# A change to a kernel

A Trainium2 kernel in Tile for eight cores. Each change is traced through the code before it is run; then its result is given, and at the end why.

## The inputs

From the reference program:

~~~python
kernel_name = 'mk_seq_preln_d1_jaxref_r4_206d28'
~~~

The reference program's inputs, by name, type and shape, before any split over the cores:

~~~text
L0_attn_x: bfloat16 [8, 1024, 256]
L0_attn_Wqkv: bfloat16 [256, 768]
L0_attn_Wo: bfloat16 [256, 256]
L0_attn_bo: bfloat16 [256]
L0_ffn_cn_w1: bfloat16 [256, 256]
L0_ffn_cn_b1: bfloat16 [256]
L0_ffn_cn_w2: bfloat16 [256, 128]
L0_ffn_cn_b2: bfloat16 [128]
L0_ffn_cn_w3: bfloat16 [128, 64]
L0_ffn_cn_b3: bfloat16 [64]
L0_ffn_cn_w4: bfloat16 [64, 1]
L0_ffn_cn_b4: bfloat16 [1]
L0_ffn_gc_w1: bfloat16 [256, 128]
L0_ffn_gc_b1: bfloat16 [128]
L0_ffn_gc_w2: bfloat16 [128, 64]
L0_ffn_gc_b2: bfloat16 [64]
L0_ffn_gc_w3: bfloat16 [64, 1]
L0_ffn_gc_b3: bfloat16 [1]
L0_ffn_adaptive_range: bfloat16 [1]
~~~

## The kernel

This version passes the check below.

~~~python
from contextlib import ExitStack
import ml_dtypes
import numpy as np
from concourse import bass, mybir
from concourse.libnrt import get_dma_mask_from_physical, logical_to_physical_core_id, PhysicalAddress
BF = mybir.dt.bfloat16
F32 = mybir.dt.float32
ACT = mybir.ActivationFunctionType
ALU = mybir.AluOpType
T, C, H, D = 1024, 256, 16, 16
G = 4
EPS = 1e-5
def input_shard_spec():
    return {"L0_attn_x": (("core_a", "core_b", "hbm"), None, None)}
def _constants():
    half = D // 2
    inv = 1.0 / 10000.0 ** (np.arange(half, dtype=np.float64) / half)
    ang = np.arange(T, dtype=np.float64)[None, :] * inv[:, None]
    cos = np.repeat(np.cos(ang), 2, axis=0)
    sin = np.repeat(np.sin(ang), 2, axis=0)
    sin[0::2] *= -1.0
    trig = np.tile(np.concatenate([cos, sin], axis=0), (4, 1))
    bf = ml_dtypes.bfloat16
    return trig.astype(bf), np.eye(128).astype(bf)
def kernel(tc, ins, outs):
    nc = tc.nc
    out = outs[0]
    trig_np, eye_np = _constants()
    trig_d = nc.inline_tensor(trig_np, name="c_trig")
    eye_d = nc.inline_tensor(eye_np, name="c_eye")
    I = {k.replace("L0_", ""): v for k, v in ins.items()}
    with (
        tc.sbuf_pool(name="const", bufs=1) as cp,
        tc.sbuf_pool(name="work", bufs=3) as wp,
        tc.psum_pool(name="ps", bufs=1) as pp,
        ExitStack() as stack,
    ):
        sp = stack.enter_context(tc.psum_pool(name="scores", bufs=3))
        nc.scalar.preload_act_table_set("natural_log_exp_and_others")
        xv = I["attn_x"][0].rearrange("(t p) c -> p t c", p=128)
        x = cp.tile([128, 8, C], BF, name="x")
        nc.sync.dma_start(out=x[:, 0:4, :], in_=xv[:, 0:4, :])
        wqkv = cp.tile([128, 2, 768], BF, name="wqkv")
        nc.scalar.dma_start(out=wqkv[:], in_=I["attn_Wqkv"][:, :].rearrange("(k p) n -> p k n", p=128))
        eye = cp.tile([128, 128], BF, name="eye")
        nc.sync.dma_start(out=eye[:], in_=eye_d[:, :])
        trig = cp.tile([128, T], BF, name="trig")
        nc.scalar.dma_start(out=trig[:], in_=trig_d[:, :])
        nc.sync.dma_start(out=x[:, 4:8, :], in_=xv[:, 4:8, :])
        def load(key, shape, view):
            t = cp.tile(shape, BF, name="w_" + key)
            nc.sync.dma_start(out=t[:], in_=view)
            return t
        wo = load("wo", [128, 2, C], I["attn_Wo"][:, :].rearrange("(k p) n -> p k n", p=128))
        w1 = load("w1", [128, 2, C], I["ffn_cn_w1"][:, :].rearrange("(k p) n -> p k n", p=128))
        w2 = load("w2", [128, 2, 128], I["ffn_cn_w2"][:, :].rearrange("(k p) n -> p k n", p=128))
        w3 = load("w3", [128, 64], I["ffn_cn_w3"][:, :])
        w4 = cp.tile([128, 2], BF, name="w4")
        nc.gpsimd.memset(w4[:], 0.0)
        b3 = cp.tile([128, 1], BF, name="b3")
        for j in range(2):
            nc.sync.dma_start(out=w4[64 * j : 64 * j + 64, j : j + 1], in_=I["ffn_cn_w4"][:, :])
            nc.sync.dma_start(
                out=b3[64 * j : 64 * j + 64, :], in_=I["ffn_cn_b3"][:].rearrange("(p o) -> p o", o=1)
            )
        b1 = load("b1", [128, 2], I["ffn_cn_b1"][:].rearrange("(k p) -> p k", p=128))
        b2 = load("b2", [128, 1], I["ffn_cn_b2"][:].rearrange("(p o) -> p o", o=1))
        b4 = load("b4", [128, 1], I["ffn_cn_b4"][:].partition_broadcast(128))
        g1 = load("g1", [128, 2, 128], I["ffn_gc_w1"][:, :].rearrange("(k p) n -> p k n", p=128))
        g2 = load("g2", [128, 64], I["ffn_gc_w2"][:, :])
        g3 = load("g3", [64, 1], I["ffn_gc_w3"][:, :])
        gb1 = load("gb1", [128, 1], I["ffn_gc_b1"][:].rearrange("(p o) -> p o", o=1))
        gb2 = load("gb2", [64, 1], I["ffn_gc_b2"][:].rearrange("(p o) -> p o", o=1))
        gb3 = load("gb3", [128, 1], I["ffn_gc_b3"][:].partition_broadcast(128))
        ar = load("ar", [128, 1], I["ffn_adaptive_range"][:].partition_broadcast(128))
        bo = load("bo", [128, C], I["attn_bo"][:].partition_broadcast(128))
        wq = cp.tile([128, 2, H, 32], BF, name="wq")
        wk = cp.tile([128, 2, H, 32], BF, name="wk")
        V = cp.tile([128, 8, H, 32], BF, name="V")
        xn = cp.tile([128, 8, C], BF, name="xn")
        xnT = cp.tile([128, 2, T], BF, name="xnT")
        Qa = cp.tile([128, G, T], BF, name="Qa")
        Ka = cp.tile([128, G, T], BF, name="Ka")
        Kr = cp.tile([128, G, T], BF, name="Kr")
        On = cp.tile([128, 8, C], BF, name="On")
        recs = cp.tile([128, 8, H], F32, name="recs")
        OT = cp.tile([128, 2, T], BF, name="OT")
        xb = cp.tile([128, 8, C], F32, name="xb")
        x1 = cp.tile([128, 8, C], F32, name="x1")
        x0 = cp.tile([128, 8, C], BF, name="x0")
        x0T = cp.tile([128, 2, T], BF, name="x0T")
        j0 = cp.tile([128, 8, C], BF, name="j0")
        n0 = cp.tile([128, 8, C], BF, name="n0")
        AB = cp.tile([128, 8, 2 * C], BF, name="AB")
        warm = cp.tile([128, 512], BF, name="warm")
        one = cp.tile([128, 1], BF, name="one")
        nc.gpsimd.memset(one[:], 1.0)
        ones = cp.tile([128, 1], BF, name="ones")
        nc.gpsimd.memset(ones[:], 1.0 / T)
        eps = cp.tile([128, 1], F32, name="eps")
        nc.gpsimd.memset(eps[:], EPS)
        tri = cp.tile([128, 2, 128], BF, name="tri")
        nc.gpsimd.memset(tri[:], 1.0)
        nc.gpsimd.affine_select(
            tri[:], tri[:], pattern=[[0, 2], [1, 128]], compare_op=ALU.is_ge, fill=0.0, base=0, channel_multiplier=-1
        )
        vcopy = nc.vector.tensor_copy
        def ln_stats(src, t0, n):
            mv = wp.tile([128, n, 2], F32, name="bnmv", bufs=3)
            for i in range(n):
                st = wp.tile([128, 6], F32, name="bnst", bufs=3)
                nc.vector.bn_stats(st[:], src[:, t0 + i, :])
                nc.vector.bn_aggr(mv[:, i, :], st[:])
            return mv
        def ln_apply(src, dst, t0, n, mv):
            r = wp.tile([128, n], F32, name="rstd", bufs=3)
            nc.scalar.activation(r[:], mv[:, :, 1], ACT.Ln, bias=eps[:])
            nc.scalar.activation(r[:], r[:], ACT.Exp, scale=-0.5)
            for i in range(n):
                nc.vector.tensor_scalar(
                    dst[:, t0 + i, :], src[:, t0 + i, :], mv[:, i, 0:1], r[:, i : i + 1], ALU.subtract, ALU.mult
                )
        misc_from = [(pp, "misc", 1)]
        I32 = mybir.dt.int32
        def ln_newton(src, dst, t0, n, mv, between={}):
            u = wp.tile([128, n], F32, name="nv", bufs=3)
            nc.vector.tensor_scalar(u[:], mv[:, :, 1], EPS, 0.5, ALU.add, ALU.mult)
            y = wp.tile([128, n], F32, name="ny", bufs=3)
            nc.vector.tensor_scalar(y[:].bitcast(I32), u[:].bitcast(I32), 1, None, ALU.logical_shift_right)
            nc.vector.tensor_scalar(y[:].bitcast(I32), y[:].bitcast(I32), -1, 0x5F3759DF - (1 << 22), ALU.mult, ALU.add)
            t = wp.tile([128, n], F32, name="nt", bufs=3)
            for it in range(2):
                nc.vector.tensor_tensor(t[:], y[:], y[:], ALU.mult)
                if it + 1 in between:
                    between[it + 1]()
                nc.vector.tensor_tensor(t[:], t[:], u[:], ALU.mult)
                nc.vector.scalar_tensor_tensor(y[:], t[:], 1.5, y[:], ALU.subtract, ALU.mult)
            for i in range(n):
                nc.vector.tensor_scalar(
                    dst[:, t0 + i, :], src[:, t0 + i, :], mv[:, i, 0:1], y[:, i : i + 1], ALU.subtract, ALU.mult
                )
        def misc(shape, dt, name):
            pool, tag, bufs = misc_from[0]
            return pool.tile(shape, dt, name=name, tag=tag, bufs=bufs)
        def transposes(src, dstT, t0, n, eng):
            ps = misc([128, 2, n, 128], BF, "tp")
            for i in range(n):
                for k in range(2):
                    nc.tensor.transpose(ps[:, k, i, :], src[:, t0 + i, k * 128 : (k + 1) * 128], eye[:])
            eng(dstT[:, :, t0 * 128 : (t0 + n) * 128], ps[:].rearrange("p k a b -> p k (a b)"))
        def project(w, dst, g, qt, ps):
            sl = slice(qt * 512, (qt + 1) * 512)
            for k in range(2):
                nc.tensor.matmul(
                    ps, w[:, k, 4 * g : 4 * g + 4, :].rearrange("p h d -> p (h d)"), xnT[:, k, sl],
                    start=(k == 0), stop=(k == 1),
                )
            nc.vector.tensor_tensor(dst[:, g, sl], ps, trig[:, sl], ALU.mult)
        swap = [i ^ 16 for i in range(32)]
        def rotate_k(g, c0, w):
            ks = wp.tile([128, 512], BF, name="ks", bufs=2)
            nc.vector.stream_shuffle(ks[:, 0:w], Ka[:, g, c0 : c0 + w], mask=swap)
            nc.vector.tensor_tensor(Kr[:, g, c0 : c0 + w], Ka[:, g, c0 : c0 + w], ks[:, 0:w], ALU.add)
        def project_k(g, qt, ps):
            project(wk, Ka, g, qt, ps)
            rotate_k(g, qt * 512, 512)
        def values(t, n, ps, eng):
            for j in range(n):
                for k in range(2):
                    nc.tensor.matmul(
                        ps[:, j, :], xnT[:, k, (t + j) * 128 : (t + j + 1) * 128], wqkv[:, k, 512:768],
                        start=(k == 0), stop=(k == 1),
                    )
            eng(V[:, t : t + n, :, 0:16], ps.rearrange("p j (h d) -> p j h d", d=16))
        def f_q(g, qt):
            return lambda: project(wq, Qa, g, qt, misc([128, 512], F32, "qp")[:])
        def f_k(g, qt):
            return lambda: project_k(g, qt, misc([128, 512], F32, "kp")[:])
        def f_v(t):
            return lambda: values(t, 2, misc([128, 2, C], F32, "vp")[:], vcopy)
        def units(qt):
            d = 4 * qt
            u = [[(kb, 0, 512, 0)] for kb in range(d)]
            return u + [[(d, 0, 512, 0)], [(d + 1, 128, 384, 0), (d + 3, 384, 128, 384)], [(d + 2, 256, 256, 0)]]
        order = [(0, 0), (1, 0), (0, 1), (1, 1), (2, 0), (3, 0), (2, 1), (3, 1)]
        steps = [(g, qt, u, i) for g, qt in order for i, u in enumerate(units(qt))]
        Ps, Os, osbs = {}, {}, {}
        def scores(s, pair):
            g, qt, unit, _ = steps[s]
            S = sp.tile([128, 2, 512], F32, name="S", tag="S", bufs=3)
            P = wp.tile([128, 2, 512], BF, name="P", bufs=8)
            Ps[s, pair] = P
            for kb, c0, w, off in unit:
                for j in range(2):
                    r = 32 * (2 * pair + j)
                    nc.tensor.matmul(
                        S[:, j, off : off + w],
                        Kr[r : r + 32, g, kb * 128 : (kb + 1) * 128],
                        Qa[r : r + 32, g, qt * 512 + c0 : qt * 512 + 512],
                        start=True, stop=True, skip_group_check=True,
                    )
            width = sum(u[2] for u in unit)
            nc.scalar.activation(P[:, :, 0:width], S[:, :, 0:width], ACT.Exp, scale=D**-0.5)
            for kb, c0, w, off in unit:
                if kb >= 4 * qt and s >= len(steps) - 2:
                    blk = P[:, :, off : off + 128]
                    nc.vector.tensor_tensor(blk, blk, tri[:], ALU.mult)
                elif kb >= 4 * qt:
                    blk = P[:, :, off : off + 128]
                    nc.gpsimd.affine_select(
                        blk, blk, pattern=[[0, 2], [1, 128]], compare_op=ALU.is_ge, fill=0.0,
                        base=0, channel_multiplier=-1,
                    )
        def weighted(s):
            g, qt, unit, i = steps[s]
            if i == 0:
                Os[g, qt] = pp.tile([128, 512], F32, name="O", tag="O", bufs=1)
            O = Os[g, qt]
            n = len(units(qt))
            for kb, c0, w, off in unit:
                for pair in range(2):
                    P = Ps[s, pair]
                    for j in range(2):
                        h = 2 * pair + j
                        nc.tensor.matmul(
                            O[32 * h : 32 * h + 32, c0:512], V[:, kb, 4 * g + h, :], P[:, j, off : off + w],
                            start=(i == 0), stop=(i == n - 1), skip_group_check=True,
                            tile_position=(0, 32 * h),
                        )
            return i == n - 1
        def normalize(g, t, osb, n):
            ps = misc([128, n, 4, 32], BF, "ot")
            for i in range(n):
                nc.tensor.transpose(
                    ps[:, i, :, :].rearrange("p h d -> p (h d)"), osb[:, i * 128 : (i + 1) * 128], eye[:]
                )
            rec = recs[:, t : t + n, 4 * g : 4 * g + 4].unsqueeze(3)
            nc.vector.reciprocal(rec, ps[:, :, :, 16:17])
            nc.vector.tensor_tensor(
                On[:, t : t + n, 64 * g : 64 * g + 64].rearrange("p t (h d) -> p t h d", d=16),
                ps[:, :, :, 0:16], rec.to_broadcast([128, n, 4, 16]), ALU.mult,
            )
        def flip(k, t, n, eng):
            ps = misc([128, n, 128], BF, "flip")
            for i in range(n):
                nc.tensor.transpose(ps[:, i, :], On[:, t + i, k * 128 : (k + 1) * 128], eye[:])
            eng(OT[:, k, t * 128 : (t + n) * 128], ps[:].rearrange("p a b -> p (a b)"))
        def finish_group(g, qt):
            osbs[g, qt] = wp.tile([128, 512], BF, name="osb", bufs=2)
            vcopy(osbs[g, qt][:], Os[g, qt][:])
        def out_proj(t, ks, dst):
            ps = misc([128, 2, C], F32, "yp")
            for j in range(2):
                for k in ks:
                    nc.tensor.matmul(
                        ps[:, j, :], OT[:, k, (t + j) * 128 : (t + j + 1) * 128], wo[:, k, :],
                        start=(k == ks[0]), stop=(k == ks[-1]),
                    )
            nc.vector.tensor_tensor(dst[:, t : t + 2, :], ps[:], xb[:, t : t + 2, :], ALU.add)
        def twist(t):
            q = [x0[:, t : t + 2, 64 * m : 64 * m + 64] for m in range(4)]
            z = [j0[:, t : t + 2, 64 * m : 64 * m + 64] for m in range(4)]
            nc.gpsimd.tensor_copy(z[0], q[2])
            nc.gpsimd.tensor_scalar(z[1], q[3], -1.0, None, ALU.mult)
            nc.gpsimd.tensor_scalar(z[2], q[0], -1.0, None, ALU.mult)
            nc.gpsimd.tensor_copy(z[3], q[1])
            nc.vector.tensor_scalar(n0[:, t : t + 2, :], x0[:, t : t + 2, :], -1.0, None, ALU.mult)
        def f_ab(t, eng):
            def go():
                ps = misc([128, 2 * C], F32, "abp")
                for k in range(2):
                    nc.tensor.matmul(
                        ps[:], x0T[:, k, t * 128 : (t + 1) * 128], wAB[:, k, :], start=(k == 0), stop=(k == 1)
                    )
                eng(AB[:, t, :], ps[:])
            return go
        gparts = [cp.tile([128, 2], F32, name=f"gs{i}") for i in range(2)]
        th0 = cp.tile([128, 4], F32, name="th0")
        def gsum(t0):
            ps = misc([128, 2], F32, "gm")
            for t in range(t0, t0 + 4):
                for k in range(2):
                    nc.tensor.matmul(
                        ps[:, k : k + 1], x0[:, t, k * 128 : (k + 1) * 128], ones[:],
                        start=(t == t0 and k == 0), stop=(t == t0 + 3), skip_group_check=True,
                    )
            nc.vector.tensor_copy(gparts[t0 // 4][:], ps[:])
        mvs = {}
        def first_half():
            def stats(t):
                out_proj(t, [0, 1], x1)
                mvs[t] = ln_stats(x1, t, 2)
            def apply(t):
                ln_apply(x1, x0, t, 2, mvs[t])
                twist(t)
            return stats, apply
        for dst, off, copy in ((wk, 256, nc.gpsimd.tensor_copy), (wq, 0, nc.gpsimd.tensor_copy)):
            src = wqkv[:, :, off : off + 256]
            for k in range(2):
                copy(dst[:, k, :, 0:16], src[:, k, :].rearrange("p (h d) -> p h d", d=16))
                s5 = src[:, k, :].rearrange("p (h i two) -> p h i two", i=8, two=2)
                d5 = dst[:, k, :, 16:32].rearrange("p h (i two) -> p h i two", two=2)
                copy(d5[:, :, :, 0], s5[:, :, :, 1])
                copy(d5[:, :, :, 1], s5[:, :, :, 0])
        nc.gpsimd.memset(V[:, :, :, 16:32], 1.0)
        def s_half():
            return sp.tile([128, 2, 512], F32, name="kq0", tag="S", bufs=3)[:, 0, :]
        def rstd(mv, n):
            r = wp.tile([128, n], F32, name="rstd", bufs=3)
            nc.scalar.activation(r[:], mv[:, :, 1], ACT.Ln, bias=eps[:])
            nc.scalar.activation(r[:], r[:], ACT.Exp, scale=-0.5)
            return r
        def shift(mv, r, n):
            nb = wp.tile([128, n], F32, name="nmean", bufs=3)
            nc.vector.scalar_tensor_tensor(nb[:], mv[:, :, 0], -1.0, r[:], ALU.mult, ALU.mult)
            return nb
        def apply_act(t, nb, r, i):
            nc.scalar.activation(
                xn[:, t, :], x[:, t, :], ACT.Identity, bias=nb[:, i : i + 1], scale=r[:, i : i + 1]
            )
        def apply_dve(t, mv, r, i):
            nc.vector.tensor_scalar(
                xn[:, t, :], x[:, t, :], mv[:, i, 0:1], r[:, i : i + 1], ALU.subtract, ALU.mult
            )
        def stats_into(mv, i, t):
            st = wp.tile([128, 6], F32, name="bnst", bufs=3)
            nc.vector.bn_stats(st[:], x[:, t, :])
            nc.vector.bn_aggr(mv[:, i, :], st[:])
        def flip_xn(t, n, dsts):
            for i in range(n):
                for k in range(2):
                    nc.tensor.transpose(dsts[k][:, i * 128 : (i + 1) * 128], xn[:, t + i, k * 128 : (k + 1) * 128], eye[:])
        def s_bf(name):
            return sp.tile([128, 2, 512], BF, name=name, tag="S", bufs=3)
        def start():
            nc.vector.memset(warm[:], 0.0)
            wps = misc([128, 512], F32, "warmp")
            for _ in range(11):
                nc.tensor.matmul(wps[:], warm[:, 0:128], warm[:], start=True, stop=True)
            mv = [wp.tile([128, 2, 2], F32, name=f"mv{i}", bufs=1) for i in range(4)]
            stats_into(mv[0], 0, 0)
            stats_into(mv[0], 1, 1)
            r0 = rstd(mv[0], 2)
            stats_into(mv[1], 0, 2)
            nb0 = shift(mv[0], r0, 2)
            stats_into(mv[1], 1, 3)
            apply_act(0, nb0, r0, 0)
            r1 = rstd(mv[1], 2)
            apply_act(1, nb0, r0, 1)
            for i in range(2):
                apply_dve(2 + i, mv[1], r1, i)
            ta, tb = misc([128, 512], BF, "tp0"), s_bf("tp1")[:, 0, :]
            flip_xn(0, 4, (ta, tb))
            stats_into(mv[2], 0, 4)
            nc.scalar.copy(xnT[:, 0, 0:512], ta[:])
            vcopy(xnT[:, 1, 0:512], tb)
            stats_into(mv[2], 1, 5)
            r2 = rstd(mv[2], 2)
            kp, qp = s_half(), s_half()
            for w, p in ((wk, kp), (wq, qp)):
                for k in range(2):
                    nc.tensor.matmul(
                        p, w[:, k, 0:4, :].rearrange("p h d -> p (h d)"), xnT[:, k, 0:512], start=(k == 0), stop=(k == 1)
                    )
            nc.vector.tensor_tensor(Ka[:, 0, 0:128], kp[:, 0:128], trig[:, 0:128], ALU.mult)
            rotate_k(0, 0, 128)
            nb2 = shift(mv[2], r2, 2)
            nc.vector.tensor_tensor(Qa[:, 0, 0:512], qp, trig[:, 0:512], ALU.mult)
            for i in range(2):
                apply_act(4 + i, nb2, r2, i)
            nc.vector.tensor_tensor(Ka[:, 0, 128:512], kp[:, 128:512], trig[:, 128:512], ALU.mult)
            scores(0, 0)
            scores(0, 1)
            rotate_k(0, 128, 384)
            project(wq, Qa, 1, 0, pp.tile([128, 512], F32, name="q10", tag="O", bufs=1)[:])
            project_k(1, 0, misc([128, 512], F32, "k10")[:])
            scores(1, 0)
            scores(1, 1)
            for i in range(2):
                stats_into(mv[3], i, 6 + i)
            scores(2, 0)
            values(0, 2, pp.tile([128, 2, C], F32, name="v0", tag="O", bufs=1)[:], vcopy)
            scores(2, 1)
            r3 = rstd(mv[3], 2)
            values(2, 2, misc([128, 2, C], F32, "v2")[:], vcopy)
            scores(3, 0)
            scores(3, 1)
            for i in range(2):
                apply_dve(6 + i, mv[3], r3, i)
        sgn = cp.tile([128, 1], F32, name="sgn")
        nc.gpsimd.memset(sgn[0:64, :], 1.0)
        nc.gpsimd.memset(sgn[64:128, :], -1.0)
        wAB = cp.tile([128, 2, 2 * C], BF, name="wAB")
        for k in range(2):
            nc.gpsimd.tensor_copy(wAB[:, k, 0:C], w1[:, k, :])
        nc.gpsimd.tensor_scalar(wAB[:, 0, C:], w1[:, 1, :], sgn[:], -1.0, ALU.mult, ALU.mult)
        nc.gpsimd.tensor_scalar(wAB[:, 1, C:], w1[:, 0, :], sgn[:], None, ALU.mult)
        g3r = cp.tile([64, 128], BF, name="g3r")
        nc.gpsimd.tensor_copy(g3r[:], g3[:].to_broadcast([64, 128]))
        b4h = cp.tile([128, 1], F32, name="b4h")
        nc.gpsimd.tensor_scalar(b4h[:], b4[:], 0.5, None, ALU.mult)
        gb3h = cp.tile([128, 1], F32, name="gb3h")
        nc.gpsimd.tensor_scalar(gb3h[:], gb3[:], 0.5, None, ALU.mult)
        c3 = cp.tile([128, 1], F32, name="c3")
        nc.gpsimd.tensor_scalar(c3[:], ar[:], 0.3, None, ALU.mult)
        c7 = cp.tile([128, 1], F32, name="c7")
        nc.gpsimd.tensor_scalar(c7[:], ar[:], 0.7, None, ALU.mult)
        mine = cp.tile([128, 8, C], BF, name="mine")
        cA = cp.tile([128, 1], F32, name="cA")
        def global_net():
            gm = wp.tile([128, 2], BF, name="gmean")
            nc.vector.tensor_tensor(gm[:], gparts[0][:], gparts[1][:], ALU.add)
            yield "PE", 0.05, 0.0
            ps = misc([128, 1], F32, "gh1")
            for k in range(2):
                nc.tensor.matmul(ps[:], g1[:, k, :], gm[:, k : k + 1], start=(k == 0), stop=(k == 1))
            yield "ACT", 0.15, 0.0
            gh1 = wp.tile([128, 1], BF, name="gh1s")
            nc.scalar.activation(gh1[:], ps[:], ACT.Gelu, bias=gb1[:])
            yield "PE", 0.03, 0.0
            ps = misc([64, 1], F32, "gh2")
            nc.tensor.matmul(ps[:], g2[:], gh1[:], start=True, stop=True)
            yield "ACT", 0.15, 0.0
            gh2 = wp.tile([64, 1], BF, name="gh2s")
            nc.scalar.activation(gh2[:], ps[:], ACT.Gelu, bias=gb2[:])
            yield "PE", 0.03, 0.0
            ps = misc([128, 1], F32, "gh3")
            nc.tensor.matmul(ps[:], g3r[:], gh2[:], start=True, stop=True)
            yield "ACT", 0.15, 0.0
            thg = wp.tile([128, 1], F32, name="thg")
            nc.scalar.activation(thg[:], ps[:], ACT.Tanh, bias=gb3h[:], scale=0.5)
            yield "DVE", 0.15, 0.0
            nc.vector.tensor_scalar(cA[:], thg[:], c7[:], 0.1, ALU.mult, ALU.add)
        chunks = [(0, 2), (2, 2), (4, 2), (6, 2), (0, 4)]
        def net(c, cyc):
            t0, n = chunks[c]
            w, half = 128 * n, 64 * n
            h1 = wp.tile([128, 2, 512], BF, name="h1", bufs=4)
            p1 = 0.19 * n
            yield "PE", 2 * p1, 0.16 * n if cyc else 0.0
            h1p = []
            for m in range(2):
                ps = fp.tile([128, 512], F32, name="h1p", tag="f", bufs=6)
                h1p.append(ps)
                if cyc == 0:
                    for k in range(2):
                        nc.tensor.matmul(
                            ps[:, 0:w], w1[:, k, m * 128 : (m + 1) * 128], x0T[:, k, t0 * 128 : t0 * 128 + w],
                            start=(k == 0), stop=(k == 1),
                        )
                else:
                    for i in range(n):
                        for q, d in enumerate(state[c, "diag"][i]):
                            nc.tensor.matmul(
                                ps[:, i * 128 : (i + 1) * 128],
                                AB[:, t0 + i, q * C + m * 128 : q * C + (m + 1) * 128], d,
                                start=(q == 0), stop=(q == 1), skip_group_check=True,
                            )
            yield "ACT", 0.3 + 0.22 * n, p1
            for m in range(2):
                nc.scalar.activation(h1[:, m, 0:w], h1p[m][:, 0:w], ACT.Gelu, bias=b1[:, m : m + 1])
            yield "PE", 0.19 * n, 0.09 * n
            ps = fp.tile([128, 512], F32, name="h2p", tag="f", bufs=6)
            for k in range(2):
                nc.tensor.matmul(ps[:, 0:w], w2[:, k, :], h1[:, k, 0:w], start=(k == 0), stop=(k == 1))
            yield "ACT", 0.15 + 0.11 * n, 0.0
            h2 = wp.tile([128, 512], BF, name="h2", bufs=4)
            nc.scalar.activation(h2[:, 0:w], ps[:, 0:w], ACT.Gelu, bias=b2[:])
            yield "PE", 0.1 * n, 0.0
            ps = fp.tile([128, 260], F32, name="h3p", tag="f", bufs=6)
            for j in range(2):
                nc.tensor.matmul(
                    ps[64 * j : 64 * j + 64, 0:half], w3[:], h2[:, j * half : (j + 1) * half], start=True, stop=True,
                    skip_group_check=True, tile_position=(0, 64 * j),
                )
            yield "ACT", 0.15 + 0.055 * n, 0.0
            h3 = wp.tile([128, 256], BF, name="h3", bufs=4)
            nc.scalar.activation(h3[:, 0:half], ps[:, 0:half], ACT.Gelu, bias=b3[:])
            yield "PE", 0.05, 0.0
            for i in range(n // 2):
                nc.tensor.matmul(
                    ps[:, 256 + i : 256 + n : n // 2], h3[:, i * 128 : (i + 1) * 128], w4[:], start=True, stop=True,
                    skip_group_check=True,
                )
            yield "ACT", 0.15, 0.0
            th = th0 if c == 4 else wp.tile([128, n], F32, name=f"th{n}", bufs=4)
            nc.scalar.activation(th[:], ps[:, 256 : 256 + n], ACT.Tanh, bias=b4h[:], scale=0.5)
            state[c, "th"] = th[:]
        def update(c, cyc):
            t0, n = chunks[c]
            def small(name):
                return wp.tile([128, n], F32, name=f"{name}{n}", bufs=4)
            cn = small("cn")
            nc.vector.tensor_scalar(cn[:], state[c, "th"], c3[:], cA[:], ALU.mult, ALU.add)
            if cyc == 2:
                for i in range(n):
                    base, js = state[c, "pre"][i]
                    nc.vector.scalar_tensor_tensor(
                        mine[:, t0 + i, :], js, cn[:, i : i + 1], base, ALU.mult, ALU.add
                    )
                return
            if cyc == 0:
                state[c, "c1"] = cn
                vs = (None, cn)
            else:
                c1 = state[c, "c1"]
                a, b, t = small("a"), small("b"), small("t")
                nc.vector.tensor_tensor(t[:], cn[:], c1[:], ALU.mult)
                nc.vector.tensor_tensor(b[:], cn[:], c1[:], ALU.add)
                nc.vector.tensor_scalar(a[:], t[:], -1.0, 1.0, ALU.mult, ALU.add)
                vs = state[c, "ab"] = (a, b)
            ds = []
            for i in range(n):
                dd = []
                for v in vs:
                    if v is None:
                        dd.append(eye[:])
                        continue
                    d = wp.tile([128, 128], BF, name="diag", bufs=16)
                    nc.vector.tensor_scalar(d[:], eye[:], v[:, i : i + 1], None, ALU.mult)
                    dd.append(d[:])
                ds.append(dd)
            state[c, "diag"] = ds
        def prefinal(c):
            t0, n = chunks[c]
            state[c, "pre"] = []
            for i in range(0, n, 2):
                yield "PE", 0.75, 0.0
                js = pp.tile([128, 2, C], F32, name="js", tag=("O", "misc")[c % 2], bufs=1)
                s2 = fp.tile([128, 2, C], F32, name="s2", tag="f", bufs=6)
                for dst, u, v in ((s2, x0, j0), (js, j0, n0)):
                    if dst is js:
                        yield "PE", 0.75, 0.2
                    for j in range(2):
                        da, db = state[c, "diag"][i + j]
                        nc.tensor.matmul(
                            dst[:, j, :], da, u[:, t0 + i + j, :], start=True, stop=False, skip_group_check=True
                        )
                        nc.tensor.matmul(
                            dst[:, j, :], db, v[:, t0 + i + j, :], start=False, stop=True, skip_group_check=True
                        )
                yield "DVE", 0.6, 0.9
                base = wp.tile([128, 2, C], F32, name="base", bufs=4)
                nc.vector.tensor_tensor(base[:], s2[:], x1[:, t0 + i : t0 + i + 2, :], ALU.add)
                state[c, "pre"] += [(base[:, j, :], js[:, j, :]) for j in range(2)]
        bad = cp.tile([1, 1], mybir.dt.int32, name="bad")
        DEN_MIN, DEN_MAX = 1e-20, 1e25
        low = cp.tile([128, 8 * H], F32, name="low")
        good = cp.tile([128, 8 * H], BF, name="good")
        def check_ranges():
            r = recs[:].rearrange("p t h -> p (t h)")
            return (
                lambda: nc.vector.tensor_scalar(low[:], r, 1.0 / DEN_MIN, None, ALU.is_le),
                lambda: nc.vector.scalar_tensor_tensor(good[:], r, 1.0 / DEN_MAX, low[:], ALU.is_ge, ALU.mult),
            )
        def count_bad():
            ps = misc([1, 8 * H], F32, "goods")
            nc.tensor.matmul(ps[:], one[:], good[:], start=True, stop=True)
            total = wp.tile([1, 1], F32, name="total", bufs=1)
            nc.vector.reduce_sum(total[:], ps[:], axis=mybir.AxisListType.X)
            nc.vector.tensor_scalar(bad[:], total[:], -1.0, float(128 * 8 * H), ALU.mult, ALU.add)
        def exact_softmax():
            span = 896 + T
            spare = AB[:].rearrange("p t c -> p (t c)")
            after = spare[:, 2048 : 2048 + span]
            before = j0[:].rearrange("p t c -> p (t c)")[:, 0:span]
            for m, base, step, cm in ((after, 896, -1, 1), (before, -896, 1, -1)):
                nc.gpsimd.memset(m, 0.0)
                nc.gpsimd.affine_select(
                    m, m, pattern=[[step, span]], compare_op=ALU.is_ge, fill=-1e30, base=base, channel_multiplier=cm
                )
            zero = wp.tile([128, 128], BF, name="zero", bufs=1)
            nc.gpsimd.memset(zero[:], 0.0)
            pick = spare[:, 0:2048].rearrange("p (h m) -> p h m", h=H)
            vcopy(pick, eye[:, 0:H].unsqueeze(2).to_broadcast([128, H, 128]))
            maxT = n0[:].rearrange("p t c -> p (t c)")[:, 0:T]
            rows = wp.tile([128, 4], F32, name="rows", bufs=1)
            nc.gpsimd.memset(rows[:], 0.0)
            for j in range(4):
                nc.gpsimd.memset(rows[32 * j : 32 * j + 32, j : j + 1], 1.0)
            ds = bass.ds
            with tc.For_i(0, 8, hint_engines=()) as t:
                top = wp.tile([128, 2, H], F32, name="top", bufs=2)
                with tc.For_i(0, G, hint_engines=()) as g:
                    for j in range(4):
                        qz = wp.tile([128, 128], BF, name="qz", bufs=4)
                        nc.vector.tensor_scalar(
                            qz[:], Qa[:, ds(g, 1), ds(t * 128, 128)].squeeze(1), rows[:, j : j + 1], None, ALU.mult
                        )
                        for half in range(2):
                            hs = slice(half * 512, half * 512 + 512)
                            ps = misc([128, 512], F32, "rowmax")
                            nc.tensor.matmul(ps[:], qz[:], Kr[:, ds(g, 1), hs].squeeze(1), start=True, stop=True)
                            nc.vector.tensor_tensor(
                                ps[:], ps[:], after[:, ds(896 + half * 512 - t * 128, 512)], ALU.add
                            )
                            nc.vector.reduce_max(
                                top[:, half : half + 1, ds(4 * g + j, 1)].squeeze(1), ps[:], axis=mybir.AxisListType.X
                            )
                neg = wp.tile([128, 128], BF, name="neg", bufs=2)
                nc.vector.memset(neg[:], 0.0)
                nc.vector.tensor_tensor(top[:, 0, :], top[:, 0, :], top[:, 1, :], ALU.max)
                nc.vector.tensor_scalar(neg[:, 0:H], top[:, 0, :], -1.0, None, ALU.mult)
                ps = misc([128, 128], BF, "maxp")
                nc.tensor.transpose(ps[:], neg[:], eye[:])
                vcopy(maxT[:, ds(t * 128, 128)], ps[:])
            O = [pp.tile([128, 512], F32, name="Ox", tag=tag, bufs=1) for tag in ("O", "misc")]
            with tc.For_i(0, G, hint_engines=()) as g:
                for qt in range(2):
                    nc.tensor.matmul(
                        O[qt][:], zero[:], trig[:, 0:512], start=True, stop=False, skip_group_check=True
                    )
                with tc.For_i(0, 8, hint_engines=()) as kb:
                    vb = wp.tile([128, 4, 32], BF, name="vb", bufs=2)
                    vcopy(vb[:], V[:, ds(kb, 1), ds(4 * g, 4), :].squeeze(1))
                    kz = wp.tile([128, 4, 128], BF, name="kz", bufs=2)
                    for j in range(4):
                        nc.vector.tensor_scalar(
                            kz[:, j, :], Kr[:, ds(g, 1), ds(kb * 128, 128)].squeeze(1), rows[:, j : j + 1], None, ALU.mult
                        )
                    for qt in range(2):
                        qs = slice(qt * 512, qt * 512 + 512)
                        for h in range(4):
                            r = 32 * h
                            ps = misc([128, 512], F32, "Sx")
                            nc.tensor.matmul(
                                ps[:], kz[:, h, :], Qa[:, ds(g, 1), qs].squeeze(1),
                                start=True, stop=False, skip_group_check=True,
                            )
                            nc.tensor.matmul(
                                ps[:], pick[:, ds(4 * g + h, 1), :].squeeze(1), maxT[:, qs], start=False, stop=True,
                                skip_group_check=True,
                            )
                            nc.vector.tensor_tensor(
                                ps[:], ps[:], before[:, ds(896 + qt * 512 - kb * 128, 512)], ALU.add
                            )
                            P = wp.tile([128, 512], BF, name="Px", bufs=4)
                            nc.scalar.activation(P[:], ps[:], ACT.Exp, scale=D**-0.5)
                            nc.tensor.matmul(
                                O[qt][r : r + 32, :], vb[:, h, :], P[:],
                                start=False, stop=False, skip_group_check=True, tile_position=(0, r),
                            )
                for qt in range(2):
                    osb = wp.tile([128, 512], BF, name="osb", bufs=2)
                    vcopy(osb[:], O[qt][:])
                    ps = misc([128, 4, 4, 32], BF, "ot")
                    for i in range(4):
                        nc.tensor.transpose(
                            ps[:, i, :, :].rearrange("p h d -> p (h d)"), osb[:, i * 128 : (i + 1) * 128], eye[:]
                        )
                    rec = wp.tile([128, 4, 4, 1], F32, name="recx", bufs=2)
                    nc.vector.reciprocal(rec[:], ps[:, :, :, 16:17])
                    nc.vector.tensor_tensor(
                        On[:, 4 * qt : 4 * qt + 4, ds(64 * g, 64)].rearrange("p t (h d) -> p t h d", d=16),
                        ps[:, :, :, 0:16], rec[:].to_broadcast([128, 4, 4, 16]), ALU.mult,
                    )
            for t in range(8):
                nc.vector.tensor_tensor(xb[:, t, :], x[:, t, :], bo[:], ALU.add)
            sums = wp.tile([128, 8, 2], F32, name="sums", bufs=1)
            with tc.For_i(0, 8, hint_engines=()) as t:
                on = wp.tile([128, C], BF, name="onx", bufs=1)
                vcopy(on[:], On[:, ds(t, 1), :].squeeze(1))
                ot = wp.tile([128, 2, 128], BF, name="otx", bufs=1)
                ps = misc([128, 2, 128], BF, "flip")
                for k in range(2):
                    nc.tensor.transpose(ps[:, k, :], on[:, k * 128 : (k + 1) * 128], eye[:])
                vcopy(ot[:], ps[:])
                ps = misc([128, C], F32, "yp")
                for k in range(2):
                    nc.tensor.matmul(ps[:], ot[:, k, :], wo[:, k, :], start=(k == 0), stop=(k == 1))
                xx = wp.tile([128, 1, C], F32, name="xx", bufs=1)
                nc.vector.tensor_tensor(xx[:], ps[:].unsqueeze(1), xb[:, ds(t, 1), :], ALU.add)
                vcopy(x1[:, ds(t, 1), :], xx[:])
                xt = wp.tile([128, 1, C], BF, name="xt", bufs=1)
                ln_newton(xx, xt, 0, 1, ln_stats(xx, 0, 1))
                vcopy(x0[:, ds(t, 1), :], xt[:])
                ps = misc([128, 2, 128], BF, "tp")
                gm = misc([128, 2], F32, "gm")
                for k in range(2):
                    xk = xt[:, 0, k * 128 : (k + 1) * 128]
                    nc.tensor.transpose(ps[:, k, :], xk, eye[:])
                    nc.tensor.matmul(gm[:, k : k + 1], xk, ones[:], start=True, stop=True, skip_group_check=True)
                vcopy(x0T[:, :, ds(t * 128, 128)], ps[:])
                vcopy(sums[:, ds(t, 1), :].squeeze(1), gm[:])
            for j in range(2):
                nc.vector.reduce_sum(
                    gparts[j][:], sums[:, 4 * j : 4 * j + 4, :].rearrange("p t k -> p k t"), axis=mybir.AxisListType.X
                )
            for t in (0, 2, 4, 6):
                twist(t)
            with tc.For_i(0, 4, hint_engines=()) as t:
                ps = misc([128, 2 * C], F32, "abp")
                for k in range(2):
                    nc.tensor.matmul(
                        ps[:], x0T[:, k, ds(t * 128, 128)], wAB[:, k, :], start=(k == 0), stop=(k == 1)
                    )
                vcopy(AB[:, ds(t, 1), :].squeeze(1), ps[:])
            for _ in net(4, 0):
                pass
        post_stats, post_apply = first_half()
        def f_norm(g, qt):
            return lambda: normalize(g, 4 * qt, osbs[g, qt], 4)
        def f_flip(k, qt):
            return lambda: flip(k, 4 * qt, 4, vcopy)
        def f_part(t):
            return lambda: out_proj(t, [0], xb)
        def f_stats(t):
            return lambda: post_stats(t)
        def f_apply(t):
            return lambda: post_apply(t)
        plan = {
            2: [lambda: transposes(xn, xnT, 4, 4, vcopy)], 3: [f_q(0, 1)], 4: [f_norm(0, 0)], 5: [f_k(0, 1)], 6: [f_v(4)],
            7: [f_norm(1, 0)], 8: [f_v(6)], 9: [f_q(1, 1)], 10: [f_q(2, 0)], 11: [f_k(1, 1)], 12: [f_q(3, 0)],
            14: [f_norm(0, 1)], 15: [f_k(2, 0)], 16: [f_k(3, 0)], 17: [f_k(2, 1)], 18: [f_flip(0, 0)], 19: [f_q(2, 1)],
            21: [f_norm(1, 1)], 22: [f_q(3, 1)],
            23: [f_flip(0, 1)], 24: [f_norm(2, 0)], 25: [f_part(4)], 26: [f_part(6)], 27: [f_norm(3, 0)],
            28: [f_k(3, 1)], 29: [f_flip(1, 0)], 30: [f_stats(0)], 31: [f_stats(2)], 32: [f_apply(0), f_apply(2)],
            34: [f_norm(2, 1)], 35: [lambda: transposes(x0, x0T, 0, 4, vcopy)], 36: [lambda: gsum(0)],
        }
        N = len(steps)
        ET = mybir.EngineType
        sent = [(0, 2), (2, 2), (4, 2), (6, 2)]
        every = [cp.tile([128, 8, n, C], BF, name=f"every{k}") for k, (_, n) in enumerate(sent)]
        comm = ExitStack()
        cc = comm.enter_context(
            tc.collective(replica_groups=[list(range(8))], shared_outs=[e[:] for e in every], sems=4)
        )
        with tc.manual_schedule(engines={ET.PE, ET.Activation, ET.DVE, ET.Pool}):
            start()
            for s in range(N + 1):
                if 3 < s + 1 < N:
                    scores(s + 1, 0)
                    scores(s + 1, 1)
                if s >= 1:
                    g, qt, unit, _ = steps[s - 1]
                    if weighted(s - 1) and (g, qt) != (G - 1, 1):
                        finish_group(g, qt)
                if 16 <= s < 24:
                    t = s - 16
                    nc.gpsimd.tensor_tensor(xb[:, t, :], x[:, t, :], bo[:], ALU.add)
                for f in plan.get(s, ()):
                    f()
            stack.close()
            fp = stack.enter_context(tc.psum_pool(name="ffn", bufs=6, reuse_waits="tile"))
            misc_from[0] = (fp, "f", 6)
            nc.scalar.preload_act_table_set("gelu_and_others")
            state = {}
            thread = net(4, 0)
            for _ in range(3):
                next(thread)
            g, qt = G - 1, 1
            osb = wp.tile([128, 512], BF, name="osb", bufs=2)
            for c0 in (0, 256):
                vcopy(osb[:, c0 : c0 + 256], Os[g, qt][:, c0 : c0 + 256])
            for t in (4, 6):
                normalize(g, t, osb[:, (t - 4) * 128 : (t - 2) * 128], 2)
            for t in (4, 6):
                flip(1, t, 2, vcopy)
            for t in (4, 6):
                ps = misc([128, 2, C], F32, "yp")
                for j in range(2):
                    nc.tensor.matmul(
                        ps[:, j, :], OT[:, 1, (t + j) * 128 : (t + j + 1) * 128], wo[:, 1, :], start=True, stop=True
                    )
                for j in range(2):
                    nc.vector.tensor_tensor(x1[:, t + j, :], ps[:, j, :], xb[:, t + j, :], ALU.add)
            for _ in range(4):
                next(thread)
            mv = ln_stats(x1, 4, 4)
            marks = check_ranges()
            ln_newton(x1, x0, 4, 4, mv, dict(zip((1, 2), marks)))
            for _ in thread:
                pass
            for t in range(4):
                f_ab(t, nc.scalar.copy)()
            count_bad()
            gsum(4)
            for t in (4, 6):
                transposes(x0, x0T, t, 2, nc.scalar.copy)
        for t in (4, 6):
            twist(t)
        with tc.If(nc.values_load(bad[0:1, 0:1], min_val=0, max_val=128 * 8 * H) != 0):
            exact_softmax()
        HOP = 0.2
        threads, free = {}, {"PE": 0.0, "ACT": 0.0, "DVE": 0.0}
        def spawn(name, gen, at, bias):
            part = next(gen, None)
            if part:
                threads[name] = [at, gen, part, bias]
        def drain(name):
            if name in threads:
                for _ in threads.pop(name)[1]:
                    pass
        def f_abs(c):
            t0, n = chunks[c]
            for t in range(t0, t0 + n):
                yield "PE", 0.5, 0.0
                ps = misc([128, 2 * C], F32, "abp")
                for k in range(2):
                    nc.tensor.matmul(
                        ps[:], x0T[:, k, t * 128 : (t + 1) * 128], wAB[:, k, :], start=(k == 0), stop=(k == 1)
                    )
                yield "DVE", 0.6, 0.0
                vcopy(AB[:, t, :], ps[:])
        now = [0.0]
        def life(c, first):
            n = chunks[c][1]
            for cyc in range(first, 3):
                if cyc == 1:
                    drain(("ab", c))
                for k, part in enumerate(net(c, cyc)):
                    if k == 1 and cyc == 0:
                        spawn(("ab", c), f_abs(c), now[0], 0.1)
                    if k == (2 if c < 2 else 4) and cyc == 2:
                        spawn(("pre", c), prefinal(c), now[0], 0.3)
                    yield part
                yield "DVE", 0.3 + (0.35 + 0.33 * n if cyc == 1 else 0.163 * n if cyc == 0 else 0.4 * n), 0.0
                if cyc == 2:
                    drain(("pre", c))
                update(c, cyc)
        def common():
            yield from global_net()
            spawn(1, first_half_life(1), now[0], 0.15)
            yield from first_half_life(0)
        def first_half_life(c):
            state[c, "th"] = th0[:, 2 * c : 2 * c + 2]
            yield "DVE", 0.65, 0.0
            update(c, 0)
            yield from life(c, 1)
        with tc.manual_schedule(engines={ET.PE, ET.Activation, ET.DVE}):
            spawn(0, common(), 0.0, 0.0)
            spawn(2, life(2, 0), 0.0, 0.3)
            spawn(3, life(3, 0), 0.0, 0.4)
            while threads:
                def start_of(name):
                    at, _, (engine, _, lead), bias = threads[name]
                    return max(at + HOP - lead, free[engine])
                name = min(threads, key=lambda k: start_of(k) + threads[k][3])
                at, gen, (engine, cost, lead), bias = threads[name]
                begin = start_of(name)
                end = max(begin + cost, at + HOP + 0.1)
                free[engine] = begin + cost
                now[0] = end
                part = next(gen, None)
                if part is None:
                    threads.pop(name, None)
                else:
                    threads[name][0], threads[name][2] = end, part
        def route(arm, rank):
            first = arm.logical - arm.logical % 8
            node = arm.node_id_4 & 1
            src = logical_to_physical_core_id(first + rank, node, trn_type="TRN2")
            dst = logical_to_physical_core_id(first, node, trn_type="TRN2")
            return PhysicalAddress.from_phys(dst), get_dma_mask_from_physical(src, dst)
        for arm in tc.SwitchCoreId([ET.Pool, ET.SP], n=512):
            rank = arm.logical % 8
            pa, mask = route(arm, rank)
            for k, (t0, n) in enumerate(sent):
                cc.remote_dma(
                    every[k][:, rank, :, :], mine[:, t0 : t0 + n, :], remote_sem=cc.sems[k], pid=pa.pnc,
                    routing_id=pa.rid, dma_engine_mask=mask,
                )
            if rank == 0:
                total = sum(bin(route(arm, r)[1]).count("1") for r in range(8))
                for k, (t0, n) in enumerate(sent):
                    nc.sync.dma_start(
                        out=out[0].rearrange("(t p) c -> p t c", p=128)[:, t0 : t0 + n, :], in_=mine[:, t0 : t0 + n, :]
                    )
                    cc.wait_inc(cc.sems[k], total, acquire=[every[k][:]])
                    for r in range(1, 8):
                        nc.sync.dma_start(
                            out=out[r].rearrange("(t p) c -> p t c", p=128)[:, t0 : t0 + n, :],
                            in_=every[k][:, r, :, :],
                        )
        comm.close()
~~~

## The check

Each version is built for the chip and then run in the instruction-level simulator with its race detector on. The run must end, and the outputs must be finite and agree with the reference within bounds. A version can fail by a data race, a semaphore race, a deadlock, NaN or inf, wrong values, a read of memory that it has not written, or a refusal by the build. The simulator fills memory that was never written with NaN and refuses most reads of bytes that still belong to an earlier tile. Tile gives a tile its slot at its first write; tiles of one tag take their slots in the order in which the code first writes them, while other ready work may be reordered; a deadlock over slots is found when the kernel is built.

## Change 1, to the kernel above

~~~diff
--- before.py
+++ after.py
@@ -92,7 +92,7 @@
         j0 = cp.tile([128, 8, C], BF, name="j0")
         n0 = cp.tile([128, 8, C], BF, name="n0")
         AB = cp.tile([128, 8, 2 * C], BF, name="AB")
-        warm = cp.tile([128, 512], BF, name="warm")
+        warm = AB[:, 0, :]
         one = cp.tile([128, 1], BF, name="one")
         nc.gpsimd.memset(one[:], 1.0)
         ones = cp.tile([128, 1], BF, name="ones")
@@ -333,10 +333,10 @@
         def s_bf(name):
             return sp.tile([128, 2, 512], BF, name=name, tag="S", bufs=3)
         def start():
-            nc.vector.memset(warm[:], 0.0)
+            nc.vector.memset(warm, 0.0)
             wps = misc([128, 512], F32, "warmp")
             for _ in range(11):
-                nc.tensor.matmul(wps[:], warm[:, 0:128], warm[:], start=True, stop=True)
+                nc.tensor.matmul(wps[:], warm[:, 0:128], warm, start=True, stop=True)
             mv = [wp.tile([128, 2, 2], F32, name=f"mv{i}", bufs=1) for i in range(4)]
             stats_into(mv[0], 0, 0)
             stats_into(mv[0], 1, 1)
@@ -431,7 +431,7 @@
             nc.scalar.activation(thg[:], ps[:], ACT.Tanh, bias=gb3h[:], scale=0.5)
             yield "DVE", 0.15, 0.0
             nc.vector.tensor_scalar(cA[:], thg[:], c7[:], 0.1, ALU.mult, ALU.add)
-        chunks = [(0, 2), (2, 2), (4, 2), (6, 2), (0, 4)]
+        chunks = [(0, 2), (2, 2), (4, 2), (6, 2), (0, 4), (4, 4)]
         def net(c, cyc):
             t0, n = chunks[c]
             w, half = 128 * n, 64 * n
@@ -483,13 +483,13 @@
                     skip_group_check=True,
                 )
             yield "ACT", 0.15, 0.0
-            th = th0 if c == 4 else wp.tile([128, n], F32, name=f"th{n}", bufs=4)
+            th = th0 if c == 4 else wp.tile([128, n], F32, name=f"th{n}", bufs=8)
             nc.scalar.activation(th[:], ps[:, 256 : 256 + n], ACT.Tanh, bias=b4h[:], scale=0.5)
             state[c, "th"] = th[:]
         def update(c, cyc):
             t0, n = chunks[c]
             def small(name):
-                return wp.tile([128, n], F32, name=f"{name}{n}", bufs=4)
+                return wp.tile([128, n], F32, name=f"{name}{n}", bufs=8)
             cn = small("cn")
             nc.vector.tensor_scalar(cn[:], state[c, "th"], c3[:], cA[:], ALU.mult, ALU.add)
             if cyc == 2:
@@ -516,7 +516,7 @@
                     if v is None:
                         dd.append(eye[:])
                         continue
-                    d = wp.tile([128, 128], BF, name="diag", bufs=16)
+                    d = wp.tile([128, 128], BF, name="diag", bufs=24)
                     nc.vector.tensor_scalar(d[:], eye[:], v[:, i : i + 1], None, ALU.mult)
                     dd.append(d[:])
                 ds.append(dd)
@@ -540,7 +540,7 @@
                             dst[:, j, :], db, v[:, t0 + i + j, :], start=False, stop=True, skip_group_check=True
                         )
                 yield "DVE", 0.6, 0.9
-                base = wp.tile([128, 2, C], F32, name="base", bufs=4)
+                base = wp.tile([128, 2, C], F32, name="base", bufs=3)
                 nc.vector.tensor_tensor(base[:], s2[:], x1[:, t0 + i : t0 + i + 2, :], ALU.add)
                 state[c, "pre"] += [(base[:, j, :], js[:, j, :]) for j in range(2)]
         bad = cp.tile([1, 1], mybir.dt.int32, name="bad")
@@ -809,8 +809,6 @@
                 if cyc == 1:
                     drain(("ab", c))
                 for k, part in enumerate(net(c, cyc)):
-                    if k == 1 and cyc == 0:
-                        spawn(("ab", c), f_abs(c), now[0], 0.1)
                     if k == (2 if c < 2 else 4) and cyc == 2:
                         spawn(("pre", c), prefinal(c), now[0], 0.3)
                     yield part
@@ -820,17 +818,24 @@
                 update(c, cyc)
         def common():
             yield from global_net()
-            spawn(1, first_half_life(1), now[0], 0.15)
-            yield from first_half_life(0)
-        def first_half_life(c):
-            state[c, "th"] = th0[:, 2 * c : 2 * c + 2]
+            spawn(1, half_life(1), now[0], 0.3)
+            yield from half_life(0)
+        def pair():
+            for k, part in enumerate(net(5, 0)):
+                if k == 1:
+                    for c in (2, 3):
+                        spawn(("ab", c), f_abs(c), now[0], 0.1)
+                yield part
+            spawn(3, half_life(3), now[0], 0.1)
+            yield from half_life(2)
+        def half_life(c):
+            state[c, "th"] = (th0 if c < 2 else state[5, "th"])[:, 2 * (c % 2) : 2 * (c % 2) + 2]
             yield "DVE", 0.65, 0.0
             update(c, 0)
             yield from life(c, 1)
         with tc.manual_schedule(engines={ET.PE, ET.Activation, ET.DVE}):
-            spawn(0, common(), 0.0, 0.0)
-            spawn(2, life(2, 0), 0.0, 0.3)
-            spawn(3, life(3, 0), 0.0, 0.4)
+            spawn(0, common(), 0.0, 0.1)
+            spawn(2, pair(), 0.0, 0)
             while threads:
                 def start_of(name):
                     at, _, (engine, _, lead), bias = threads[name]
~~~

### Trace

1. The diff, hunk by hunk.
 - `warm` becomes the view `AB[:, 0, :]` ([128, 512] BF); the `warm` tile goes.
 - In `start`, the memset and the 11 warm-up matmuls use that view; PSUM tag "misc".
 - `chunks` gains index 5, `(4, 4)`.
 - `th{n}` goes from 4 to 8 buffers.
 - `small` tags (cn2, a2, b2, t2) go from 4 to 8.
 - "diag" goes from 16 to 24.
 - "base" goes from 4 to 3.
 - `life` no longer spawns `f_abs`.
 - `common` uses `half_life`; the new `pair` runs `net(5, 0)` over blocks 4 to 7, spawns `f_abs` for 2 and 3, then `half_life(3)` and `half_life(2)`; `th` is sliced from `th0` or `state[5, "th"]`.
 - The opening spawns become thread 0 (`common`, bias 0.1) and thread 2 (`pair`, bias 0).

2. `warm`. Who writes AB[:, 0, :] before the matmuls read it? `nc.vector.memset(warm, 0.0)` does, under that view. The next writer is `f_ab(0)`, `eng(AB[:, t, :], ps[:])`, which Tile orders after the matmul reads as a write after a read. 2*C = 512, so the shape holds. Closed.

3. Index 5. With n = 4, w = 512 and half = 256: `ps[:, 256 : 256 + n]` ends at column 260 of [128, 260], and h3 is 256 wide. x0T columns 512 to 1023 exist. The th4 tile is [128, 4]; `2 * (c % 2)` gives columns 0:2 for c = 2 and 2:4 for c = 3. For each m the tanh columns are `256 + i : 256 + n : n // 2`, so blocks land in order. Shapes close.

4. Buffer counts. Diags: 2 per chunk in cycle 0 (the other is `eye`), 4 in cycle 1, so 6 x 4 = 24 and no slot recycles. th2: cycles 1 and 2 of four chunks, 8. Space: diag adds 2 KiB, base gives back 2 KiB, warm gives back 1 KiB, the small tiles add little. Closed.

5. The `f_abs` spawn. At k = 1 of `net(5, 0)`, ("ab", 2) and ("ab", 3) start; `life(c, 1)` drains them before cycle 1 reads AB. Blocks 0 to 3 have AB from `f_ab`. Closed.

6. The order of emission. `update` begins `nc.vector.tensor_scalar(cn[:], state[c, "th"], c3[:], cA[:], ALU.mult, ALU.add)`, so every update reads `cA`. The only write of `cA` is the last line of `global_net`, in thread 0. Does thread 0 emit it before `pair` reaches `update(2, 0)`? No drain or condition ties the two; only the greedy loop decides, and it works on constants, so it can be run by hand. Key = start + bias.

7. First trips.
 - Thread 2 PE 1.52: start 0.20 against thread 0's key 0.30. PE free 1.72; ab2 and ab3 spawn at 1.72, bias 0.1.
 - Thread 2 ACT 1.18, lead 0.76: 1.16 to 2.34.
 - Thread 0 PE (key 1.82): 1.72 to 1.77.
 - ab2 PE (2.02): 1.92 to 2.42.
 - Thread 2 PE 0.76 (2.42, against thread 0's 2.44): to 3.18.
 - Thread 0 ACT: 2.34 to 2.49.
 - ab2 DVE: 2.62 to 3.22.
 - Thread 0 PE (3.28, a tie with ab3, thread 0 first in the dict): 3.18 to 3.21.
 - ab3 PE (3.31): 3.21 to 3.71.

8. Middle trips.
 - Thread 2 ACT 0.59: 3.38 to 3.97.
 - ab2 PE (3.81): 3.71 to 4.21.
 - ab3 DVE (4.01): 3.91 to 4.51.
 - Thread 0 ACT (4.07): 3.97 to 4.12.
 - Thread 2 PE 0.4 (4.21): to 4.61.
 - ab2 DVE (4.61): 4.51 to 5.11, and ab2 ends.
 - Thread 0 PE (4.71): 4.61 to 4.64.
 - Thread 2 ACT 0.37 (4.81): to 5.18; ab3 PE (4.81, other engine, so the tie is harmless): 4.71 to 5.21.
 - Thread 0 ACT tanh (5.28): 5.18 to 5.33. Its next part is the `cA` step: DVE, earliest 5.53, key 5.63.

9. The deciding trips.
 - Thread 2 PE 0.05 (5.38): part ends 5.48.
 - ab3 DVE: earliest 5.41, key 5.51, below 5.63, so it goes first. DVE free 6.01.
 - The `cA` step is now max(5.53, 6.01) + 0.1 = 6.11.
 - Thread 2 ACT tanh (5.68): 5.68 to 5.83. The net ends, `spawn(3, half_life(3), now[0], 0.1)` enters at 5.83, and `half_life(2)` yields DVE 0.65.
 - Keys: thread 2 max(6.03, 6.01) + 0 = 6.03; thread 0 6.11; thread 3 6.13. Thread 2 is taken, and resuming it runs `update(2, 0)`.

10. What that emits. `update(2, 0)` writes an instruction reading `cA[:]` while the `tensor_scalar(cA[:], thg[:], ...)` line has not been traced. Could another line have written `cA`? `cA = cp.tile([128, 1], F32, name="cA")` is followed by no memset, and `exact_softmax` does not touch it. Could the scheduler move the read behind the write? Dependences follow the traced order, so the later write can only be ordered after this read; and the block is a `manual_schedule` over DVE, the engine of both. The read has no producer. In the earlier version thread 2 carried bias 0.3 and thread 0 bias 0.0, which pulled the other way; the new biases reverse that.

11. "base" with 3 buffers serves four chunks, one base each, read by the cycle-2 update of its chunk. A fourth base traced ahead of every such update would block DVE; whether that occurs needs the trips after the failing point, so it stays a possibility that ranks lower. js sharing O and misc by parity is unaltered.

12. Forecast. The certain fault is the read of `cA` before any write, fixed by the deterministic order in steps 7 to 9 with a margin of 0.08. It is met when chunk 2's first update is traced or run, ahead of any base slot. NaN would follow only if such a read were let through. The expected failure is a read of memory never written.

Verdict before the run: it reads memory that it has not written, or goes out of bounds (chance of passing: 6 in 100).

### Result

The version read memory that it had not written, or went out of bounds.

~~~text
concourse.bass_interp.WorkerFailure: Worker process crashed during simulation: 1 (exit code 1), 2 (exit code 1), 3 (exit code 1), 4 (exit code 1), 5 (exit code 1), 6 (exit code 1), 7 (exit code 1), 8 (exit code 1)
Worker 1 raised RuntimeError: Attempt to read data for sbuf tensor cA_215 (id: 60) accessed memory that's uninitialized
(The other workers' errors are in this exception's `raised`, and on stderr.)
~~~

## Trying a fix

Steps 6 to 10 of the trace found it: `cA_215` in the message is the tile `cA`, read by `update(2, 0)` before the last line of `global_net` is traced. The new order of threads set it off. A repair can tie the end of `pair`'s net to that write, whatever the biases.

~~~diff
--- before.py
+++ after.py
@@ -817,6 +817,7 @@
                     drain(("pre", c))
                 update(c, cyc)
+        shared = global_net()
         def common():
-            yield from global_net()
+            yield from shared
             spawn(1, half_life(1), now[0], 0.3)
             yield from half_life(0)
@@ -827,4 +828,6 @@
                         spawn(("ab", c), f_abs(c), now[0], 0.1)
                 yield part
+            for _ in shared:
+                pass
             spawn(3, half_life(3), now[0], 0.1)
             yield from half_life(2)
~~~

Running `shared` to its end before either half starts traces the write of `cA` ahead of every update; `common` then finds it exhausted and goes on. The costs are unchanged. Traced onward, `update(2, 2)` precedes the other three bases and `js` of chunk 0, and `update(3, 2)` precedes `js` of chunk 1. At most five of the six "f" slots are held in the trips counted. A slip in this hand count remains the main risk. Chance of passing: 89 in 100.

The patched version passed the check.

The run confirms that the patch cures the fault in the simulator; the patched version was not run on a chip. At the failing point only the `cA` line is left in `shared`, so that line alone is traced early, and the change is kept. The loop gives up its choice of place for that line, and still charges its 0.15 to DVE afterwards. The order behind 3 "base" buffers still rests on costs and biases, with no drain across chunks.

## Why change 1 failed

The deciding rule is that Tile builds dependences in traced order: a read traced before a tile's only write has no producer, and that write can only come after it. Here the order comes from the greedy loop's fixed costs and biases.

In the kernel that passed first, the same read had no drain either. Biases of 0.0 for thread 0 and 0.3 for chunk 2 led to an order that passed.

By the code the result on a chip would be harmed: cn would be computed from whatever bytes `cA` held. Not run.

The trace in hindsight. The forecast was right, by the true cause. Step 9 decided it: its keys recount correctly from the printed costs, as do the trips of steps 7 and 8.

Step 3 has a slip: "for each m the tanh columns". The true loop is `for i in range(n // 2)`, and with n = 4 it fills columns 256 + i and 258 + i; its conclusion stands.

The result settles steps 6 and 10: nothing but the loop's order could put the write first. It also settles step 11's doubt for the failing version: a deadlock over slots is found when the kernel is built, and this kernel was built and reached the simulation, so 3 "base" buffers did not deadlock it. For the same reason step 12 is wrong to set the bad read ahead of any base slot: a deadlock there would have stopped the build before the read was run. The patched version still has 3, and passed.

To carry over. When biases or threads of a build-time greedy scheduler change, check that every shared tile's writer is still emitted before each reader: either a drain or condition forces it, or the loop's fixed order is recounted with the new figures. An order that rests on the figures alone has to be recounted at each change of them.
